# A change to a kernel

A Trainium2 kernel in raw Bass. Each change is traced through the code before it is run; then its result is given, and at the end why.

## The inputs

From the reference program:

~~~python
kernel_name = 'mk_gnn_preln_d2_gnn_r32_c69fe7'
~~~

The reference program's inputs, by name, type and shape:

~~~text
x: float32 [3125, 64]
src: int32 [103125]
dst: int32 [103125]
edge_weight: float32 [103125]
L0_gnn_W: float32 [64, 128]
L0_gnn_bn_gamma: float32 [64]
L0_gnn_bn_beta: float32 [64]
L0_gnn_bn_mean: float32 [64]
L0_gnn_bn_var: float32 [64]
L1_gnn_manifold_weights: float32 [11]
~~~

## The kernel

This version passes the check below. Parts that the changes do not touch are left out, as marked.

~~~python
from contextlib import ExitStack
import concourse.bass as bass
from concourse import mybir
F32 = mybir.dt.float32
F16 = mybir.dt.float16
I32 = mybir.dt.int32
I16 = mybir.dt.int16
ALU = mybir.AluOpType
ACT = mybir.ActivationFunctionType
AX = mybir.AxisListType
N = 3125
C = 64
P = 125
NJ = N // P
E = 103125
T = E // P
G = 11
SLOTS = 3
NG = T // G
BODY = NG // SLOTS
OH = 3
CHUNK = 500
BPC = CHUNK // P
CHUNKS = [(c * CHUNK, min(CHUNK, N - c * CHUNK)) for c in range(-(-N // CHUNK))]
NC = len(CHUNKS)
LAYERS = 10
UJ = 5
NQ = NJ // UJ
RESIDENT = (1, 4)
STREAMED = (NC - 1) * (NQ - len(RESIDENT))
RING = 3
LN_EPS = 1e-5
BN_EPS = 1e-5
NORM_EPS = 1e-8
W_UP = 512.0
RSQRT_MAGIC = float(0x5F3759DF)
A_HI = 2.0 ** -11
H_UP = 4096.0
UNSCALE = 1.0 / (W_UP * A_HI * H_UP)
def gnn_kernel(nc, x_d, src_d, dst_d, ew_d, w_d, gamma_d, beta_d, mean_d, var_d, mix_d, out_d):
    p_d = nc.dram_tensor("p_rows", (N, C), F32, kind="Internal").ap()
    q_d = nc.dram_tensor("q_rows", (N, C), F32, kind="Internal").ap()
    key_d = nc.dram_tensor("key_rows", (T, P), F32, kind="Internal").ap()
    adj_d = nc.dram_tensor("adjacency", (N * N + P, 1), F32, kind="Internal").ap()
    adj_rows = adj_d[0:N * N, :].rearrange("(j p d) o -> p j (d o)", p=P, d=N)
    split_d = nc.dram_tensor("split_units", (STREAMED, P, UJ * 2 * CHUNK), F16, kind="Internal").ap()
    ctx = ExitStack()
    with ctx:
        def sb(name, shape, dt):
            return ctx.enter_context(nc.sbuf_tensor(name, shape, dt))
        def sem(name):
            return ctx.enter_context(nc.semaphore(name))
        ps = [ctx.enter_context(nc.psum_tensor(f"bank{b}", [128, 512], F32)) for b in range(8)]
# ... lines 54 to 56 left out
        hh_all = sb("hh_all", [P, 4, NJ, 2 * C], F16)
        hh = [[hh_all[:, 2 * a + s] for s in range(2)] for a in range(2)]
        stage0 = sb("stage0", [P, UJ * CHUNK], F32)
        UNIT = UJ * 2 * CHUNK
        LAST = NJ * 2 * P
        n_res = (NC - 1) * len(RESIDENT)
        ARENA = (n_res + RING) * UNIT + LAST
        arena = sb("arena", [P, ARENA], F16)
# ... lines 65 to 69 left out
        at = [0]
        def carve(shape, dt):
            n = 1
            for s in shape:
                n *= s
            halves = n if dt in (F16, I16) else 2 * n
            at[0] += at[0] % 2
            v = arena[:, at[0]:at[0] + halves]
            at[0] += halves
            assert at[0] <= ARENA
            v = v if dt == F16 else v.bitcast(dt)
            if len(shape) == 2:
                v = v.rearrange("p (a b) -> p a b", b=shape[1])
            return v
        src_i = carve([T], I32)
        dst_i = carve([T], I32)
        w_up = carve([T], F32)
        src_f = carve([T], F32)
        key_f = carve([T], F32)
        to_spare = carve([T], F32)
        iota16 = carve([N + 1], I16)
        onehot = [carve([N + 1], F16) for _ in range(OH)]
        ident = carve([P], F32)
        before = carve([P], F32)
        iota_sq = carve([P], I32)
        spare_i = carve([1], I32)
        keyrow = [carve([G, P], F32) for _ in range(SLOTS)]
        equal = carve([G, P], F32)
        repeat = [carve([G, P], F32) for _ in range(SLOTS)]
        count = carve([G], F32)
        shift = carve([G], F32)
        src_x = [carve([G], I32) for _ in range(SLOTS)]
        dst_x = [carve([G], I32) for _ in range(SLOTS)]
        adj_x = [carve([G], I32) for _ in range(SLOTS)]
        src_c = [carve([G], F32) for _ in range(SLOTS)]
        w_c = [carve([G], F32) for _ in range(SLOTS)]
        w_sum = [carve([G], F32) for _ in range(SLOTS)]
        gathers_at = at[0]
        p_g = [carve([G, C], F32) for _ in range(SLOTS)]
        q_g = [carve([G, C], F32) for _ in range(SLOTS)]
        norm_s = arena[:, gathers_at:gathers_at + 2 * NJ * C].bitcast(F32).rearrange("p (j c) -> p j c", c=C)
        assert at[0] >= gathers_at + 2 * NJ * C
        messages_at = at[0]
        pre = [carve([G, C], F32) for _ in range(SLOTS)]
        msg = [carve([G, C], F32) for _ in range(SLOTS)]
        h0t = arena[:, messages_at:messages_at + 2 * N].bitcast(F32)
        assert at[0] >= messages_at + 2 * N
        msg16 = [carve([G, 2 * C], F16) for _ in range(SLOTS)]
        key_t = carve([G, P], F32)
        zeros = carve([N], F32)
        zeros16 = carve([128 + CHUNK], F16)
        norm_c = carve([NJ, C], F32)
        pq = hh_all[:, 0:2].rearrange("p a j c -> p (a j c)").bitcast(F32).rearrange("p (j c) -> p j c", c=2 * C)
        w_nat = carve([2 * C], F32)
# ... lines 124 to 129 left out
        stat = [sb(f"stat{k}", [P, NJ], F32) for k in range(4)]
# ... lines 131 to 138 left out
        edges_loaded, x_loaded, bn_loaded, mix_loaded, w_loaded = (
            sem(n) for n in ("edges_loaded", "x_loaded", "bn_loaded", "mix_loaded", "w_loaded"))
        iotas_ready, ident_ready, zeros_ready = sem("iotas_ready"), sem("ident_ready"), sem("zeros_ready")
        zero_filled = sem("zero_filled")
        key_ready, key_turned, key_t_copied, key_stored = (
            sem("key_ready"), sem("key_turned"), sem("key_t_copied"), sem("key_stored"))
        h0_ready, h0_turned, h0t_copied = sem("h0_ready"), sem("h0_turned"), sem("h0t_copied")
        w_turned, w_folded, pq_made, pq_ready, pq_stored = (
            sem("w_turned"), sem("w_folded"), sem("pq_made"), sem("pq_ready"), sem("pq_stored"))
        dve_step = sem("dve_step")
        keyrow_loaded = [sem(f"keyrow_loaded{s}") for s in range(SLOTS)]
        gathered = [sem(f"gathered{s}") for s in range(SLOTS)]
        keyrow_free, tiles_begun, groups_begun, repeat_ready, repeat_summed, prep_ready = (
            sem("keyrow_free"), sem("tiles_begun"), sem("groups_begun"), sem("repeat_ready"), sem("repeat_summed"), sem("prep_ready"))
        scattered = sem("scattered")
        pre_ready, msg_hi_ready, msg_ready = sem("pre_ready"), sem("msg_hi_ready"), sem("msg_ready")
        msg_done = sem("msg_done")
# ... lines 156 to 178 left out
        SPLITS = [(c, q, UJ * q, UJ) for c, q in units] + [(NC - 1, 0, 0, 20), (NC - 1, 1, 20, 5)]
        def split_out(c, q):
            if c == NC - 1:
                return last_adj[:, 20 * q:20 + 5 * q]
            return res[resident_of[c, q]] if (c, q) in resident_of else ring[streamed_of[c, q] % 2]
        @block.sync
        def _(sp):
            for dram, tile in ((src_d, src_i), (dst_d, dst_i), (ew_d, w_up)):
                sp.dma_start(tile, dram.rearrange("(p t) -> p t", t=T)).then_inc(edges_loaded, 16)
            sp.dma_start(z_acc[:], x_d.rearrange("(j p) c -> p j c", p=P)).then_inc(x_loaded, 16)
            sp.dma_start(w_nat[0:C, :], w_d).then_inc(w_loaded, 16)
            for k, dram in enumerate((gamma_d, beta_d, mean_d, var_d)):
                sp.dma_start(bn[:, k, :], dram.partition_broadcast(P)).then_inc(bn_loaded, 16)
            sp.dma_start(mix[:], mix_d.partition_broadcast(P)).then_inc(mix_loaded, 16)
            sp.wait_ge(key_t_copied, 3)
            sp.dma_start(key_d.rearrange("(a q) p -> q a p", q=T // G), key_t[0:T // G]).then_inc(key_stored, 16)
            sp.wait_ge(pq_ready, 1)
            sp.dma_start(p_d.rearrange("(j p) c -> p j c", p=P), pq[:, :, 0:C]).then_inc(pq_stored, 16)
            sp.dma_start(q_d.rearrange("(j p) c -> p j c", p=P), pq[:, :, C:2 * C]).then_inc(pq_stored, 16)
            sp.wait_ge(zeros_ready, 1)
            for j in range(NJ):
                sp.dma_start(adj_rows[:, j, :], zeros).then_inc(zero_filled, 16)
            sp.wait_ge(key_stored, 16)
            key_flat = key_d.rearrange("t p -> (t p)")
            with sp.Fori(0, BODY) as i:
                for s in range(SLOTS):
                    sp.wait_ge(keyrow_free, i * SLOTS + (s + 1))
                    sp.dma_start(keyrow[s].rearrange("p a b -> p (a b)"),
                                 key_flat[bass.ds((i * SLOTS + s) * (G * P), G * P)].partition_broadcast(P)
                                 ).then_inc(keyrow_loaded[s], 16)
            sp.wait_ge(scattered, 16 * T + 16)
            sp.wait_ge(hh_ready, NC)
            for k, (c, q, j0, nj) in enumerate(SPLITS):
                d0, nd = CHUNKS[c]
                if k >= 2:
                    sp.wait_ge(stage_free, k - 1)
                sp.dma_start(stage[k % 2][:, 0:nj * nd].rearrange("p (j d) -> p j d", d=nd),
                             adj_rows[:, j0:j0 + nj, d0:d0 + nd]).then_inc(adj_loaded[k % 2], 16)
# ... lines 217 to 227 left out
        def _(pool):
            nc.gpsimd.iota(iota16, pattern=[[1, N + 1]], base=0, channel_multiplier=0).then_inc(iotas_ready, 1)
            nc.gpsimd.iota(iota_sq, pattern=[[1, P]], base=0, channel_multiplier=-1).then_inc(iotas_ready, 1)
            nc.gpsimd.iota(spare_i, pattern=[[1, 1]], base=N * N, channel_multiplier=1).then_inc(iotas_ready, 1)
            nc.gpsimd.iota(iota_fold, pattern=[[1, C]], base=0, channel_multiplier=-1).then_inc(iotas_ready, 1)
            pool.sem_inc(tiles_begun, 2 * G)
            pool.wait_ge(zeros_ready, 1)
            nc.gpsimd.dma_start(adj_d[N * N:N * N + P, :], zeros[:, 0:1]).then_inc(scattered, 16)
            pool.wait_ge(pq_stored, 32)
            pool.wait_ge(zero_filled, 16 * NJ)
            def group(i, s):
                pool.wait_ge(prep_ready, i * SLOTS + (s + 1))
                pool.sem_inc(groups_begun, 1)
                for k in range(G):
                    t = i * (SLOTS * G) + (s * G + k)
                    nc.gpsimd.indirect_dma_start(
                        out=p_g[s][:, k, :], out_offset=None, in_=p_d,
                        in_offset=bass.IndirectOffsetOnAxis(ap=src_x[s][:, k:k + 1], axis=0)).then_inc(gathered[s], 16)
                    nc.gpsimd.indirect_dma_start(
                        out=q_g[s][:, k, :], out_offset=None, in_=q_d,
                        in_offset=bass.IndirectOffsetOnAxis(ap=dst_x[s][:, k:k + 1], axis=0)).then_inc(gathered[s], 16)
                    pool.wait_ge(scattered, t * 16 + 16)
                    pool.sem_inc(tiles_begun, 1)
                    nc.gpsimd.indirect_dma_start(
                        out=adj_d, out_offset=bass.IndirectOffsetOnAxis(ap=adj_x[s][:, k:k + 1], axis=0),
                        in_=w_sum[s][:, k:k + 1], in_offset=None, compute_op=ALU.add).then_inc(scattered, 16)
            with nc.gpsimd.Fori(0, BODY) as i:
                for s in range(SLOTS):
                    group(i, s)
        @block.scalar
        def _(act):
            def message(i, s):
                act.wait_ge(pre_ready, i * SLOTS + (s + 1))
                nc.scalar.activation(msg[s], pre[s], ACT.Silu).then_inc(msg_done, 1)
                act.wait_ge(msg_done, i * SLOTS + (s + 1))
                nc.scalar.activation(msg16[s][:, :, 0:C], msg[s], ACT.Copy).then_inc(msg_hi_ready, 1)
            with nc.scalar.Fori(0, BODY) as i:
                for s in range(SLOTS):
                    message(i, s)
            act.wait_ge(out0_ready, 1)
            for c, (d0, nd) in enumerate(CHUNKS):
                if c >= 2:
                    act.wait_ge(out0_turned, c - 1)
                nc.scalar.activation(halves_sb[c % 2][:, 0:nd], ps[c][:, 0:nd], ACT.Copy).then_inc(out0_copied, 1)
            act.wait_ge(h1_ready, 1)
# ... lines 273 to 311 left out
        def _(dve):
            done = [0]
            def link(ins):
                done[0] += 1
                ins.then_inc(dve_step, 1)
                dve.wait_ge(dve_step, done[0])
# ... lines 318 to 344 left out
            nc.vector.tensor_scalar(before, iota_sq, 0.0, None, ALU.is_lt)
# ... lines 346 to 348 left out
            dve.sem_inc(ident_ready, 1)
            dve.wait_ge(edges_loaded, 48)
            link(nc.vector.tensor_copy(src_f, src_i))
            link(nc.vector.scalar_tensor_tensor(out=key_f, in0=src_f, scalar=float(N), in1=dst_i,
                                                op0=ALU.mult, op1=ALU.add))
            dve.sem_inc(key_ready, 1)
            link(nc.vector.tensor_scalar(w_up, w_up, W_UP, None, ALU.mult))
            link(nc.vector.tensor_copy(stat[0][:, 0:1], spare_i))
            link(nc.vector.tensor_scalar(to_spare, key_f, -1.0, stat[0][:, 0:1], ALU.mult, ALU.add))
            for k in range(3):
                na = min(4, G - 4 * k)
                dve.wait_ge(key_turned, k + 1)
                nc.vector.tensor_copy(key_t[0:T // G, 4 * k:4 * k + na, :],
                                      ps[k][0:T // G, 0:na * P].rearrange("q (a p) -> q a p", p=P)
                                      ).then_inc(key_t_copied, 1)
# ... lines 364 to 385 left out
            dve.sem_inc(pq_ready, 1)
            PREP, USE = 9, 1
            base0 = done[0]
            def prep(g, slot_turn, s, step0):
                step = [0]
                def did(ins):
                    step[0] += 1
                    ins.then_inc(dve_step, 1)
                    dve.wait_ge(dve_step, step0 + step[0])
                cols = bass.ds(g * G, G)
                dve.wait_ge(tiles_begun, g * G + 1)
                did(nc.vector.tensor_copy(w_c[s], w_up[:, cols]))
                dve.wait_ge(keyrow_loaded[s], slot_turn * 16 + 16)
                did(nc.vector.tensor_tensor(equal, keyrow[s], key_f[:, cols].unsqueeze(2).to_broadcast([P, G, P]),
                                            ALU.is_equal))
                dve.sem_inc(keyrow_free, 1)
                did(nc.vector.tensor_tensor(repeat[s], equal, before.unsqueeze(1).to_broadcast([P, G, P]), ALU.mult))
                dve.sem_inc(repeat_ready, 1)
                did(nc.vector.tensor_reduce(out=count, in_=repeat[s], axis=AX.X, op=ALU.add))
                did(nc.vector.scalar_tensor_tensor(out=shift, in0=count, scalar=1.0, in1=to_spare[:, cols],
                                                   op0=ALU.min, op1=ALU.mult))
                nc.vector.tensor_copy(src_x[s], src_i[:, cols])
                nc.vector.tensor_copy(dst_x[s], dst_i[:, cols])
                did(nc.vector.tensor_copy(src_c[s], src_f[:, cols]))
                did(nc.vector.tensor_tensor(adj_x[s], shift, key_f[:, cols], ALU.add))
                dve.wait_ge(repeat_summed, g + 1)
                did(nc.vector.tensor_tensor(w_sum[s], w_c[s], ps[7][0:P, 0:G], ALU.add))
                dve.sem_inc(prep_ready, 1)
                assert step[0] == PREP - 1
            def use(g, slot_turn, s, step0):
                dve.wait_ge(gathered[s], slot_turn * (32 * G) + 32 * G)
                nc.vector.tensor_tensor(pre[s], p_g[s], q_g[s], ALU.add).then_inc(pre_ready, 1)
                for k in range(G):
                    t = g * G + k
                    if k == OH:
                        dve.wait_ge(msg_hi_ready, g + 1)
                        nc.vector.tensor_tensor(msg16[s][:, :, C:2 * C], msg[s], msg16[s][:, :, 0:C],
                                                ALU.subtract).then_inc(msg_ready, 1)
                    dve.wait_ge(onehot_free, t + 1)
                    nc.vector.tensor_scalar(onehot[(s * G + k) % OH], iota16, src_c[s][:, k:k + 1], None,
                                            ALU.is_equal).then_inc(onehot_ready, 1)
            S = PREP - 1
            prep(0, 0, 0, base0)
# ... lines 429 to 466 left out
            STEPS = 17
# ... lines 468 to 477 left out
                        def did(ins):
                            step[0] += 1
                            ins.then_inc(dve_step, 1)
                            dve.wait_ge(dve_step, i * (2 * NC * STEPS) + (base1 + kk * STEPS + step[0]))
# ... lines 482 to 512 left out
        def _(pe):
            pe.wait_ge(ident_ready, 1)
            pe.wait_ge(key_ready, 1)
            for k in range(3):
                for a in range(4 * k, min(4 * k + 4, G)):
                    last = nc.tensor.transpose(ps[k][0:T // G, (a % 4) * P:(a % 4 + 1) * P],
                                               key_f[:, a * (T // G):(a + 1) * (T // G)], ident)
                last.then_inc(key_turned, 1)
            pe.wait_ge(w_loaded, 16)
            for h in range(2):
                last = nc.tensor.transpose(ps[3][0:C, h * C:(h + 1) * C], w_nat[0:C, h * C:(h + 1) * C],
# ... lines 524 to 547 left out
            def sum_repeats(g, s):
                pe.wait_ge(repeat_ready, g + 1)
                for k in range(G):
                    last = nc.tensor.matmul(ps[7][0:P, k:k + 1], repeat[s][:, k, :], w_c[s][:, k:k + 1],
                                            start=True, stop=True)
                last.then_inc(repeat_summed, 1)
            def add_messages(g, s):
                pe.wait_ge(msg_ready, g + 1)
                for k in range(G):
                    pe.wait_ge(onehot_ready, g * G + (k + 1))
                    for c, (d0, nd) in enumerate(CHUNKS):
                        last = nc.tensor.matmul(ps[c][:, 0:nd], msg16[s][:, k, :],
                                                onehot[(s * G + k) % OH][:, d0:d0 + nd], start=False, stop=False)
                    last.then_inc(onehot_free, 1)
            sum_repeats(0, 0)
            with nc.tensor.Fori(0, BODY - 1) as i:
                for s in range(SLOTS):
                    sum_repeats(i * SLOTS + (s + 1), (s + 1) % SLOTS)
                    add_messages(i * SLOTS + s, s)
            for s in range(SLOTS):
                g = (BODY - 1) * SLOTS + s
                if g + 1 < NG:
                    sum_repeats(g + 1, (s + 1) % SLOTS)
                add_messages(g, s)
            for c, (d0, nd) in enumerate(CHUNKS):
                last = nc.tensor.matmul(ps[c][:, 0:nd], zeros16[:, 0:128], zeros16[:, 128:128 + nd],
                                        start=False, stop=True)
            last.then_inc(out0_ready, 1)
            for c, (d0, nd) in enumerate(CHUNKS):
                pe.wait_ge(out0_copied, c + 1)
# ... lines 578 to 583 left out
            def turn(c, k, b):
                pe.wait_ge(bank_free, k + (NC + 1))
                for u in range(CHUNKS[c][1] // P):
                    last = nc.tensor.matmul(ps[TURN[c]][0:P, u * C:(u + 1) * C], halves_sb[b][:, u * P:(u + 1) * P],
                                            fold[:], start=True, stop=True)
                last.then_inc(turned, 1)
            with nc.tensor.Fori(0, LAYERS // 2) as i:
                for half in range(2):
                    for c, (d0, nd) in enumerate(CHUNKS):
# ... lines 593 to 595 left out
                        for j in range(NJ):
# ... lines 597 to 615 left out
                            if j == 12 and c > 0:
                                turn(c - 1, k - 1, (kk - 1) % 2)
                        last.then_inc(product_ready, 1)
                    turn(NC - 1, k, kk % 2)
ACC = [0, 1, 2, 0, 1, 2, 3]
TURN = [4, 5, 6, 4, 5, 6, 7]
_INS = ['x', 'src', 'dst', 'edge_weight', 'L0_gnn_W', 'L0_gnn_bn_gamma', 'L0_gnn_bn_beta', 'L0_gnn_bn_mean',
        'L0_gnn_bn_var', 'L1_gnn_manifold_weights']
def kernel(**inputs):
# ... lines 625 to 630 left out
    for name in _INS:
        a = _np.ascontiguousarray(inputs[name])
        arrays[f"in_{name}_dram"] = a
        args.append(nc.dram_tensor(f"in_{name}_dram", a.shape, _mybir.dt.from_np(a.dtype), kind="ExternalInput").ap())
    args.append(nc.dram_tensor("out_0_dram", (N, C), _mybir.dt.float32, kind="ExternalOutput").ap())
# ... lines 636 to 639 left out
~~~

## The check

Each version is built for the chip and then run in the instruction-level simulator with its race detector on. The run must end, and the outputs must be finite and agree with the reference within bounds. A version can fail by a data race, a semaphore race, a deadlock, NaN or inf, wrong values, a read of memory that it has not written, or a refusal by the build. The simulator fills memory that was never written with NaN and refuses most reads of bytes that still belong to an earlier tile.

## Change 1, to the kernel above

~~~diff
--- before.py
+++ after.py
@@ -19,6 +19,12 @@
 NG = T // G
 BODY = NG // SLOTS
 OH = 3
+BUNDLES = [tuple(range(k, min(k + 2, G))) for k in range(0, G, 2)]
+NB = len(BUNDLES)
+PIECES = [(0, 6), (6, G)]
+WINDOW = P
+TROWS = T // G
+Q_UP = 256.0
 CHUNK = 500
 BPC = CHUNK // P
 CHUNKS = [(c * CHUNK, min(CHUNK, N - c * CHUNK)) for c in range(-(-N // CHUNK))]
@@ -39,9 +45,10 @@
 UNSCALE = 1.0 / (W_UP * A_HI * H_UP)
 def gnn_kernel(nc, x_d, src_d, dst_d, ew_d, w_d, gamma_d, beta_d, mean_d, var_d, mix_d, out_d):
     p_d = nc.dram_tensor("p_rows", (N, C), F32, kind="Internal").ap()
-    q_d = nc.dram_tensor("q_rows", (N, C), F32, kind="Internal").ap()
+    q_d = nc.dram_tensor("q_rows", (N + 1, C), F32, kind="Internal").ap()
+    q16_d = nc.dram_tensor("q_halves", (N, 2 * C), F16, kind="Internal").ap()
     key_d = nc.dram_tensor("key_rows", (T, P), F32, kind="Internal").ap()
-    adj_d = nc.dram_tensor("adjacency", (N * N + P, 1), F32, kind="Internal").ap()
+    adj_d = nc.dram_tensor("adjacency", (N * N + 2 * P, 1), F32, kind="Internal").ap()
     adj_rows = adj_d[0:N * N, :].rearrange("(j p d) o -> p j (d o)", p=P, d=N)
     split_d = nc.dram_tensor("split_units", (STREAMED, P, UJ * 2 * CHUNK), F16, kind="Internal").ap()
     ctx = ExitStack()
@@ -81,45 +88,62 @@
             if len(shape) == 2:
                 v = v.rearrange("p (a b) -> p a b", b=shape[1])
             return v
-        src_i = carve([T], I32)
-        dst_i = carve([T], I32)
+        src_f = carve([T], F32)
+        dst_f = carve([T], F32)
         w_up = carve([T], F32)
-        src_f = carve([T], F32)
         key_f = carve([T], F32)
         to_spare = carve([T], F32)
+        in_window = carve([T], F32)
+        cols = carve([T], F32)
+        q_index = carve([T], I32)
+        w16 = carve([T, 2], F16)
+        window_node = carve([NG], F32)
+        first_node = carve([NG], F32)
+        first_i = carve([NG], I32)
+        outside = carve([NG], I32)
         iota16 = carve([N + 1], I16)
         onehot = [carve([N + 1], F16) for _ in range(OH)]
         ident = carve([P], F32)
-        before = carve([P], F32)
+        ones = carve([P], F32)
+        before = carve([2, P], F16)
         iota_sq = carve([P], I32)
         spare_i = carve([1], I32)
+        spare_f = carve([1], F32)
+        row_f = carve([1], F32)
+        rows_at = at[0]
         keyrow = [carve([G, P], F32) for _ in range(SLOTS)]
-        equal = carve([G, P], F32)
-        repeat = [carve([G, P], F32) for _ in range(SLOTS)]
+        dstrow = [carve([G, P], I32) for _ in range(SLOTS)]
+        rows = [arena[:, rows_at + k * 2 * G * P:rows_at + (k + 1) * 2 * G * P].bitcast(F32)
+                .rearrange("p (a b) -> p a b", b=P) for k in range(6)]
+        src_row_i, dst_row_i, w_row, src_row, dst_row, key_row = rows
+        src_row_i, dst_row_i = src_row_i.bitcast(I32), dst_row_i.bitcast(I32)
+        pick_dst = [carve([G, P], F16) for _ in range(SLOTS)]
+        REP = sum((2 * len(b) - 1) * P for b in BUNDLES)
+        repeat = [carve([REP], F16) for _ in range(SLOTS)]
         count = carve([G], F32)
         shift = carve([G], F32)
         src_x = [carve([G], I32) for _ in range(SLOTS)]
-        dst_x = [carve([G], I32) for _ in range(SLOTS)]
+        q_x = carve([G], I32)
         adj_x = [carve([G], I32) for _ in range(SLOTS)]
         src_c = [carve([G], F32) for _ in range(SLOTS)]
-        w_c = [carve([G], F32) for _ in range(SLOTS)]
+        key_c = carve([G], F32)
+        node_c = carve([1], F32)
+        w16_c = [carve([G, 2], F16) for _ in range(SLOTS)]
+        later = [carve([2 * G], F32) for _ in range(SLOTS)]
         w_sum = [carve([G], F32) for _ in range(SLOTS)]
+        q_window = [carve([2 * C], F16) for _ in range(SLOTS)]
         gathers_at = at[0]
         p_g = [carve([G, C], F32) for _ in range(SLOTS)]
-        q_g = [carve([G, C], F32) for _ in range(SLOTS)]
+        msg = [carve([G, C], F32) for _ in range(SLOTS)]
         norm_s = arena[:, gathers_at:gathers_at + 2 * NJ * C].bitcast(F32).rearrange("p (j c) -> p j c", c=C)
-        assert at[0] >= gathers_at + 2 * NJ * C
-        messages_at = at[0]
-        pre = [carve([G, C], F32) for _ in range(SLOTS)]
-        msg = [carve([G, C], F32) for _ in range(SLOTS)]
-        h0t = arena[:, messages_at:messages_at + 2 * N].bitcast(F32)
-        assert at[0] >= messages_at + 2 * N
+        h0t = arena[:, gathers_at:gathers_at + 2 * N].bitcast(F32)
+        assert at[0] >= gathers_at + 2 * N
         msg16 = [carve([G, 2 * C], F16) for _ in range(SLOTS)]
-        key_t = carve([G, P], F32)
         zeros = carve([N], F32)
         zeros16 = carve([128 + CHUNK], F16)
         norm_c = carve([NJ, C], F32)
         pq = hh_all[:, 0:2].rearrange("p a j c -> p (a j c)").bitcast(F32).rearrange("p (j c) -> p j c", c=2 * C)
+        q16 = hh_all[:, 2]
         w_nat = carve([2 * C], F32)
         w_t = carve([2 * C], F32)
         w_fold = carve([2 * C], F32)
@@ -140,16 +164,20 @@
             sem(n) for n in ("edges_loaded", "x_loaded", "bn_loaded", "mix_loaded", "w_loaded"))
         iotas_ready, ident_ready, zeros_ready = sem("iotas_ready"), sem("ident_ready"), sem("zeros_ready")
         zero_filled = sem("zero_filled")
-        key_ready, key_turned, key_t_copied, key_stored = (
-            sem("key_ready"), sem("key_turned"), sem("key_t_copied"), sem("key_stored"))
+        key_ready, rows_turned, columns_copied, columns_ready, key_stored = (
+            sem(n) for n in ("key_ready", "rows_turned", "columns_copied", "columns_ready", "key_stored"))
+        firsts_ready, firsts_spread, inside_ready, inside_summed, windows_ready = (
+            sem(n) for n in ("firsts_ready", "firsts_spread", "inside_ready", "inside_summed", "windows_ready"))
+        window_made, window_out = sem("window_made"), sem("window_out")
+        q_ready, q_step, q_landed = sem("q_ready"), sem("q_step"), sem("q_landed")
         h0_ready, h0_turned, h0t_copied = sem("h0_ready"), sem("h0_turned"), sem("h0t_copied")
         w_turned, w_folded, pq_made, pq_ready, pq_stored = (
             sem("w_turned"), sem("w_folded"), sem("pq_made"), sem("pq_ready"), sem("pq_stored"))
         dve_step = sem("dve_step")
         keyrow_loaded = [sem(f"keyrow_loaded{s}") for s in range(SLOTS)]
         gathered = [sem(f"gathered{s}") for s in range(SLOTS)]
-        keyrow_free, tiles_begun, groups_begun, repeat_ready, repeat_summed, prep_ready = (
-            sem("keyrow_free"), sem("tiles_begun"), sem("groups_begun"), sem("repeat_ready"), sem("repeat_summed"), sem("prep_ready"))
+        keyrow_free, bundles_begun, groups_begun, repeat_ready, repeat_out, prep_ready = (
+            sem("keyrow_free"), sem("bundles_begun"), sem("groups_begun"), sem("repeat_ready"), sem("repeat_out"), sem("prep_ready"))
         scattered = sem("scattered")
         pre_ready, msg_hi_ready, msg_ready = sem("pre_ready"), sem("msg_hi_ready"), sem("msg_ready")
         msg_done = sem("msg_done")
@@ -183,29 +211,40 @@
             return res[resident_of[c, q]] if (c, q) in resident_of else ring[streamed_of[c, q] % 2]
         @block.sync
         def _(sp):
-            for dram, tile in ((src_d, src_i), (dst_d, dst_i), (ew_d, w_up)):
-                sp.dma_start(tile, dram.rearrange("(p t) -> p t", t=T)).then_inc(edges_loaded, 16)
             sp.dma_start(z_acc[:], x_d.rearrange("(j p) c -> p j c", p=P)).then_inc(x_loaded, 16)
+            for dram, tile in ((src_d, src_row_i), (dst_d, dst_row_i), (ew_d, w_row)):
+                sp.dma_start(tile[0:TROWS], dram.rearrange("(a q p) -> q a p", q=TROWS, p=P)
+                             ).then_inc(edges_loaded, 16)
             sp.dma_start(w_nat[0:C, :], w_d).then_inc(w_loaded, 16)
             for k, dram in enumerate((gamma_d, beta_d, mean_d, var_d)):
                 sp.dma_start(bn[:, k, :], dram.partition_broadcast(P)).then_inc(bn_loaded, 16)
             sp.dma_start(mix[:], mix_d.partition_broadcast(P)).then_inc(mix_loaded, 16)
-            sp.wait_ge(key_t_copied, 3)
-            sp.dma_start(key_d.rearrange("(a q) p -> q a p", q=T // G), key_t[0:T // G]).then_inc(key_stored, 16)
+            sp.wait_ge(key_ready, 1)
+            sp.dma_start(key_d.rearrange("(a q) p -> q a p", q=TROWS), key_row[0:TROWS]).then_inc(key_stored, 16)
             sp.wait_ge(pq_ready, 1)
             sp.dma_start(p_d.rearrange("(j p) c -> p j c", p=P), pq[:, :, 0:C]).then_inc(pq_stored, 16)
-            sp.dma_start(q_d.rearrange("(j p) c -> p j c", p=P), pq[:, :, C:2 * C]).then_inc(pq_stored, 16)
+            sp.dma_start(q_d[0:N, :].rearrange("(j p) c -> p j c", p=P), pq[:, :, C:2 * C]).then_inc(pq_stored, 16)
             sp.wait_ge(zeros_ready, 1)
-            for j in range(NJ):
-                sp.dma_start(adj_rows[:, j, :], zeros).then_inc(zero_filled, 16)
+            sp.dma_start(q_d[N:N + 1, :], zeros[0:1, 0:C]).then_inc(pq_stored, 16)
+            sp.dma_start(q16_d.rearrange("(j p) c -> p j c", p=P), q16).then_inc(pq_stored, 16)
+            sp.wait_ge(pq_stored, 64)
             sp.wait_ge(key_stored, 16)
+            sp.wait_ge(columns_ready, 1)
+            sp.wait_ge(windows_ready, 1)
             key_flat = key_d.rearrange("t p -> (t p)")
             with sp.Fori(0, BODY) as i:
                 for s in range(SLOTS):
-                    sp.wait_ge(keyrow_free, i * SLOTS + (s + 1))
+                    g = i * SLOTS + s
+                    node = sp.value_load(first_i[0:1, bass.ds(g, 1)], min_val=0, max_val=N - WINDOW)
+                    sp.wait_ge(keyrow_free, g + 1)
                     sp.dma_start(keyrow[s].rearrange("p a b -> p (a b)"),
-                                 key_flat[bass.ds((i * SLOTS + s) * (G * P), G * P)].partition_broadcast(P)
+                                 key_flat[bass.ds(g * (G * P), G * P)].partition_broadcast(P)
                                  ).then_inc(keyrow_loaded[s], 16)
+                    sp.dma_start(dstrow[s].rearrange("p a b -> p (a b)"),
+                                 dst_d[bass.ds(g * (G * P), G * P)].partition_broadcast(P)
+                                 ).then_inc(keyrow_loaded[s], 16)
+                    sp.wait_ge(window_out, g * 2 + 2)
+                    sp.dma_start(q_window[s], q16_d[bass.ds(node, WINDOW), :]).then_inc(keyrow_loaded[s], 16)
             sp.wait_ge(scattered, 16 * T + 16)
             sp.wait_ge(hh_ready, NC)
             for k, (c, q, j0, nj) in enumerate(SPLITS):
@@ -230,40 +269,80 @@
             nc.gpsimd.iota(iota_sq, pattern=[[1, P]], base=0, channel_multiplier=-1).then_inc(iotas_ready, 1)
             nc.gpsimd.iota(spare_i, pattern=[[1, 1]], base=N * N, channel_multiplier=1).then_inc(iotas_ready, 1)
             nc.gpsimd.iota(iota_fold, pattern=[[1, C]], base=0, channel_multiplier=-1).then_inc(iotas_ready, 1)
-            pool.sem_inc(tiles_begun, 2 * G)
+            pool.sem_inc(bundles_begun, 2 * NB)
             pool.wait_ge(zeros_ready, 1)
-            nc.gpsimd.dma_start(adj_d[N * N:N * N + P, :], zeros[:, 0:1]).then_inc(scattered, 16)
-            pool.wait_ge(pq_stored, 32)
+            nc.gpsimd.dma_start(adj_d[N * N:N * N + 2 * P, :].rearrange("(p a) o -> p (a o)", a=2), zeros[:, 0:2]
+                                ).then_inc(scattered, 16)
+            pool.wait_ge(pq_stored, 64)
+            pool.wait_ge(windows_ready, 1)
             pool.wait_ge(zero_filled, 16 * NJ)
             def group(i, s):
                 pool.wait_ge(prep_ready, i * SLOTS + (s + 1))
                 pool.sem_inc(groups_begun, 1)
-                for k in range(G):
-                    t = i * (SLOTS * G) + (s * G + k)
-                    nc.gpsimd.indirect_dma_start(
-                        out=p_g[s][:, k, :], out_offset=None, in_=p_d,
-                        in_offset=bass.IndirectOffsetOnAxis(ap=src_x[s][:, k:k + 1], axis=0)).then_inc(gathered[s], 16)
-                    nc.gpsimd.indirect_dma_start(
-                        out=q_g[s][:, k, :], out_offset=None, in_=q_d,
-                        in_offset=bass.IndirectOffsetOnAxis(ap=dst_x[s][:, k:k + 1], axis=0)).then_inc(gathered[s], 16)
-                    pool.wait_ge(scattered, t * 16 + 16)
-                    pool.sem_inc(tiles_begun, 1)
-                    nc.gpsimd.indirect_dma_start(
-                        out=adj_d, out_offset=bass.IndirectOffsetOnAxis(ap=adj_x[s][:, k:k + 1], axis=0),
-                        in_=w_sum[s][:, k:k + 1], in_offset=None, compute_op=ALU.add).then_inc(scattered, 16)
+                for bundle in BUNDLES:
+                    for k in bundle:
+                        nc.gpsimd.indirect_dma_start(
+                            out=p_g[s][:, k, :], out_offset=None, in_=p_d,
+                            in_offset=bass.IndirectOffsetOnAxis(ap=src_x[s][:, k:k + 1], axis=0)
+                        ).then_inc(gathered[s], 16)
+                    pool.wait_ge(scattered, i * (SLOTS * G * 16) + (s * G + bundle[0]) * 16 + 16)
+                    pool.sem_inc(bundles_begun, 1)
+                    for k in bundle:
+                        nc.gpsimd.indirect_dma_start(
+                            out=adj_d, out_offset=bass.IndirectOffsetOnAxis(ap=adj_x[s][:, k:k + 1], axis=0),
+                            in_=w_sum[s][:, k:k + 1], in_offset=None, compute_op=ALU.add).then_inc(scattered, 16)
+                g = i * SLOTS + s
+                some_outside = pool.value_load(outside[0:1, bass.ds(g, 1)], min_val=0, max_val=G * P)
+                with pool.If(some_outside > 0):
+                    nc.gpsimd.tensor_copy(q_x, q_index[:, bass.ds(g * G, G)]).then_inc(q_step, 1)
+                    pool.wait_ge(q_step, 1)
+                    pool.sem_clear(q_step)
+                    pool.wait_ge(gathered[s], i * (16 * G) + 16 * G)
+                    pool.sem_inc(groups_begun, 1)
+                    for k in range(G):
+                        nc.gpsimd.indirect_dma_start(
+                            out=p_g[s][:, k, :], out_offset=None, in_=q_d,
+                            in_offset=bass.IndirectOffsetOnAxis(ap=q_x[:, k:k + 1], axis=0),
+                            compute_op=ALU.add).then_inc(q_landed, 16)
+                    pool.wait_ge(q_landed, 16 * G)
+                    pool.sem_clear(q_landed)
+                pool.sem_inc(q_ready, 1)
             with nc.gpsimd.Fori(0, BODY) as i:
                 for s in range(SLOTS):
                     group(i, s)
         @block.scalar
         def _(act):
-            def message(i, s):
-                act.wait_ge(pre_ready, i * SLOTS + (s + 1))
-                nc.scalar.activation(msg[s], pre[s], ACT.Silu).then_inc(msg_done, 1)
-                act.wait_ge(msg_done, i * SLOTS + (s + 1))
+            act.sem_inc(window_out, 2 * SLOTS)
+            act.wait_ge(zeros_ready, 1)
+            for j in range(NJ):
+                nc.scalar.dma_start(adj_rows[:, j, :], zeros).then_inc(zero_filled, 16)
+            def window_rows(g, s, piece):
+                k0, k1 = PIECES[piece]
+                act.wait_ge(window_made, g * 2 + (piece + 1))
+                if piece == 0:
+                    nc.scalar.activation(later[s], ps[7][0:P, REP_AT:REP_AT + 2 * G], ACT.Copy).then_inc(repeat_out, 1)
+                nc.scalar.activation(msg[s][:, k0:k1, :],
+                                     ps[7][0:P, 0:(k1 - k0) * C].rearrange("p (k c) -> p k c", c=C),
+                                     ACT.Copy, scale=1.0 / Q_UP).then_inc(window_out, 1)
+            def message(g, s):
+                act.wait_ge(pre_ready, g + 1)
+                nc.scalar.activation(msg[s], msg[s], ACT.Silu).then_inc(msg_done, 1)
+                act.wait_ge(msg_done, g + 1)
                 nc.scalar.activation(msg16[s][:, :, 0:C], msg[s], ACT.Copy).then_inc(msg_hi_ready, 1)
-            with nc.scalar.Fori(0, BODY) as i:
+            window_rows(0, 0, 0)
+            window_rows(0, 0, 1)
+            with nc.scalar.Fori(0, BODY - 1) as i:
                 for s in range(SLOTS):
-                    message(i, s)
+                    window_rows(i * SLOTS + (s + 1), (s + 1) % SLOTS, 0)
+                    message(i * SLOTS + s, s)
+                    window_rows(i * SLOTS + (s + 1), (s + 1) % SLOTS, 1)
+            for s in range(SLOTS):
+                g = (BODY - 1) * SLOTS + s
+                if g + 1 < NG:
+                    window_rows(g + 1, (s + 1) % SLOTS, 0)
+                message(g, s)
+                if g + 1 < NG:
+                    window_rows(g + 1, (s + 1) % SLOTS, 1)
             act.wait_ge(out0_ready, 1)
             for c, (d0, nd) in enumerate(CHUNKS):
                 if c >= 2:
@@ -342,25 +421,57 @@
             layernorm_relu(z_acc[:], norm_c, norm_s).then_inc(h0_ready, 1)
             dve.wait_ge(iotas_ready, 4)
             link(nc.vector.tensor_scalar(ident, iota_sq, 0.0, None, ALU.is_equal))
-            nc.vector.tensor_scalar(before, iota_sq, 0.0, None, ALU.is_lt)
+            nc.vector.memset(ones, 1.0)
+            nc.vector.memset(before[:, 0, :], 1.0)
+            nc.vector.tensor_scalar(before[:, 1, :], iota_sq, 0.0, None, ALU.is_lt)
+            link(nc.vector.tensor_copy(spare_f, spare_i))
+            nc.vector.tensor_scalar(row_f, spare_f, -float(N * N), None, ALU.add)
             nc.vector.tensor_scalar(fold_b, iota_fold, -float(C), None, ALU.is_equal)
             link(nc.vector.tensor_scalar(fold[:], iota_fold, 0.0, None, ALU.is_equal))
             link(nc.vector.tensor_tensor(fold[:], fold[:], fold_b, ALU.add))
             dve.sem_inc(ident_ready, 1)
             dve.wait_ge(edges_loaded, 48)
-            link(nc.vector.tensor_copy(src_f, src_i))
-            link(nc.vector.scalar_tensor_tensor(out=key_f, in0=src_f, scalar=float(N), in1=dst_i,
+            nc.vector.tensor_copy(dst_row[0:TROWS], dst_row_i[0:TROWS])
+            link(nc.vector.tensor_copy(src_row[0:TROWS], src_row_i[0:TROWS]))
+            link(nc.vector.scalar_tensor_tensor(
+                out=key_row[0:TROWS].rearrange("q a p -> q (a p)"),
+                in0=src_row[0:TROWS].rearrange("q a p -> q (a p)"), scalar=float(N),
+                in1=dst_row[0:TROWS].rearrange("q a p -> q (a p)"), op0=ALU.mult, op1=ALU.add))
+            dve.sem_inc(key_ready, 1)
+            for n, column in enumerate((src_f, dst_f, w_up)):
+                for half, (a0, a1) in enumerate(((0, 6), (6, G))):
+                    dve.wait_ge(rows_turned, 2 * n + half + 1)
+                    nc.vector.tensor_copy(column[:, a0 * TROWS:a1 * TROWS],
+                                          ps[2 * (n % 2) + half][0:P, 0:(a1 - a0) * TROWS]
+                                          ).then_inc(columns_copied, 1)
+            dve.wait_ge(columns_copied, 6)
+            link(nc.vector.scalar_tensor_tensor(out=key_f, in0=src_f, scalar=float(N), in1=dst_f,
                                                 op0=ALU.mult, op1=ALU.add))
-            dve.sem_inc(key_ready, 1)
+            dve.sem_inc(columns_ready, 1)
             link(nc.vector.tensor_scalar(w_up, w_up, W_UP, None, ALU.mult))
-            link(nc.vector.tensor_copy(stat[0][:, 0:1], spare_i))
-            link(nc.vector.tensor_scalar(to_spare, key_f, -1.0, stat[0][:, 0:1], ALU.mult, ALU.add))
-            for k in range(3):
-                na = min(4, G - 4 * k)
-                dve.wait_ge(key_turned, k + 1)
-                nc.vector.tensor_copy(key_t[0:T // G, 4 * k:4 * k + na, :],
-                                      ps[k][0:T // G, 0:na * P].rearrange("q (a p) -> q a p", p=P)
-                                      ).then_inc(key_t_copied, 1)
+            link(nc.vector.tensor_copy(w16[:, :, 0], w_up))
+            link(nc.vector.tensor_tensor(w16[:, :, 1], w_up, w16[:, :, 0], ALU.subtract))
+            link(nc.vector.tensor_scalar(to_spare, key_f, -1.0, spare_f, ALU.mult, ALU.add))
+            second = to_spare.rearrange("p (g k) -> p g k", k=G)[:, :, 1:G:2]
+            link(nc.vector.tensor_scalar(second, second, float(P), None, ALU.add))
+            dve.wait_ge(firsts_spread, 1)
+            link(nc.vector.tensor_scalar(first_node, ps[4][0:P, 0:NG], float(N - WINDOW), None, ALU.min))
+            nc.vector.tensor_copy(first_i, first_node)
+            nc.vector.tensor_scalar(window_node, first_node, row_f, None, ALU.add)
+            grouped = (lambda v: v.rearrange("p (g k) -> p g k", k=G))
+            link(nc.vector.tensor_tensor(grouped(cols), grouped(dst_f),
+                                         first_node.unsqueeze(2).to_broadcast([P, NG, G]), ALU.subtract))
+            link(nc.vector.tensor_scalar(in_window, cols, 0.0, None, ALU.is_ge))
+            link(nc.vector.scalar_tensor_tensor(out=in_window, in0=cols, scalar=float(WINDOW), in1=in_window,
+                                                op0=ALU.is_lt, op1=ALU.mult))
+            link(nc.vector.tensor_scalar(cols, dst_f, -1.0, float(N), ALU.mult, ALU.add))
+            link(nc.vector.tensor_tensor(cols, cols, in_window, ALU.mult))
+            link(nc.vector.tensor_tensor(q_index, cols, dst_f, ALU.add))
+            link(nc.vector.tensor_reduce(out=first_node, in_=grouped(in_window), axis=AX.X, op=ALU.add))
+            dve.sem_inc(inside_ready, 1)
+            dve.wait_ge(inside_summed, 1)
+            link(nc.vector.tensor_scalar(outside, ps[5][0:P, 0:NG], -1.0, float(G * P), ALU.mult, ALU.add))
+            dve.sem_inc(windows_ready, 1)
             dve.wait_ge(bn_loaded, 64)
             link(nc.vector.tensor_scalar(bias, bn[:, 3, :], BN_EPS, None, ALU.add))
             rsqrt(link, inv, bn[:, 3, :], bias)
@@ -383,8 +494,11 @@
                                         bias.unsqueeze(1).to_broadcast([P, nj, C]), ALU.add)
                 link(nc.vector.tensor_copy(pq[:, d0 // P:d0 // P + nj, C:2 * C], got[:, :, C:2 * C]))
                 dve.sem_inc(pq_copied, 1)
+            link(nc.vector.tensor_scalar(q16[:, :, 0:C], pq[:, :, C:2 * C], Q_UP, None, ALU.mult))
+            link(nc.vector.scalar_tensor_tensor(out=q16[:, :, C:2 * C], in0=pq[:, :, C:2 * C], scalar=Q_UP,
+                                                in1=q16[:, :, 0:C], op0=ALU.mult, op1=ALU.subtract))
             dve.sem_inc(pq_ready, 1)
-            PREP, USE = 9, 1
+            STEPS0 = 6
             base0 = done[0]
             def prep(g, slot_turn, s, step0):
                 step = [0]
@@ -392,29 +506,41 @@
                     step[0] += 1
                     ins.then_inc(dve_step, 1)
                     dve.wait_ge(dve_step, step0 + step[0])
-                cols = bass.ds(g * G, G)
-                dve.wait_ge(tiles_begun, g * G + 1)
-                did(nc.vector.tensor_copy(w_c[s], w_up[:, cols]))
-                dve.wait_ge(keyrow_loaded[s], slot_turn * 16 + 16)
-                did(nc.vector.tensor_tensor(equal, keyrow[s], key_f[:, cols].unsqueeze(2).to_broadcast([P, G, P]),
-                                            ALU.is_equal))
+                own = bass.ds(g * G, G)
+                dve.wait_ge(bundles_begun, g * NB + 1)
+                nc.vector.tensor_copy(w16_c[s], w16[:, own, :])
+                nc.vector.tensor_copy(src_x[s], src_f[:, own])
+                nc.vector.tensor_copy(src_c[s], src_f[:, own])
+                nc.vector.tensor_copy(node_c, window_node[:, bass.ds(g, 1)])
+                did(nc.vector.tensor_copy(key_c, key_f[:, own]))
+                dve.wait_ge(keyrow_loaded[s], slot_turn * 48 + 48)
+                at = 0
+                for bundle in BUNDLES:
+                    for n, k in enumerate(bundle):
+                        w = (n + 1) * P
+                        nc.vector.scalar_tensor_tensor(
+                            out=repeat[s][:, at:at + w],
+                            in0=keyrow[s][:, bundle[0]:k + 1, :].rearrange("p a b -> p (a b)"),
+                            scalar=key_c[:, k:k + 1],
+                            in1=before[:, 1 - n:2, :].rearrange("p a b -> p (a b)"),
+                            op0=ALU.is_equal, op1=ALU.mult, accum_out=count[:, k:k + 1])
+                        at += w
+                did(nc.vector.tensor_scalar(pick_dst[s], dstrow[s], node_c, None, ALU.is_equal))
                 dve.sem_inc(keyrow_free, 1)
-                did(nc.vector.tensor_tensor(repeat[s], equal, before.unsqueeze(1).to_broadcast([P, G, P]), ALU.mult))
                 dve.sem_inc(repeat_ready, 1)
-                did(nc.vector.tensor_reduce(out=count, in_=repeat[s], axis=AX.X, op=ALU.add))
-                did(nc.vector.scalar_tensor_tensor(out=shift, in0=count, scalar=1.0, in1=to_spare[:, cols],
+                did(nc.vector.scalar_tensor_tensor(out=shift, in0=count, scalar=1.0, in1=to_spare[:, own],
                                                    op0=ALU.min, op1=ALU.mult))
-                nc.vector.tensor_copy(src_x[s], src_i[:, cols])
-                nc.vector.tensor_copy(dst_x[s], dst_i[:, cols])
-                did(nc.vector.tensor_copy(src_c[s], src_f[:, cols]))
-                did(nc.vector.tensor_tensor(adj_x[s], shift, key_f[:, cols], ALU.add))
-                dve.wait_ge(repeat_summed, g + 1)
-                did(nc.vector.tensor_tensor(w_sum[s], w_c[s], ps[7][0:P, 0:G], ALU.add))
+                did(nc.vector.tensor_tensor(adj_x[s], shift, key_f[:, own], ALU.add))
+                dve.wait_ge(repeat_out, g + 1)
+                did(nc.vector.tensor_reduce(out=shift, in_=later[s].rearrange("p (k h) -> p k h", h=2), axis=AX.X, op=ALU.add))
+                did(nc.vector.tensor_tensor(w_sum[s], w_up[:, own], shift, ALU.add))
                 dve.sem_inc(prep_ready, 1)
-                assert step[0] == PREP - 1
+                assert step[0] == STEPS0
             def use(g, slot_turn, s, step0):
-                dve.wait_ge(gathered[s], slot_turn * (32 * G) + 32 * G)
-                nc.vector.tensor_tensor(pre[s], p_g[s], q_g[s], ALU.add).then_inc(pre_ready, 1)
+                dve.wait_ge(gathered[s], slot_turn * (16 * G) + 16 * G)
+                dve.wait_ge(q_ready, g + 1)
+                dve.wait_ge(window_out, g * 2 + (2 + 2 * SLOTS))
+                nc.vector.tensor_tensor(msg[s], p_g[s], msg[s], ALU.add).then_inc(pre_ready, 1)
                 for k in range(G):
                     t = g * G + k
                     if k == OH:
@@ -424,7 +550,7 @@
                     dve.wait_ge(onehot_free, t + 1)
                     nc.vector.tensor_scalar(onehot[(s * G + k) % OH], iota16, src_c[s][:, k:k + 1], None,
                                             ALU.is_equal).then_inc(onehot_ready, 1)
-            S = PREP - 1
+            S = STEPS0
             prep(0, 0, 0, base0)
             with nc.vector.Fori(0, BODY - 1) as i:
                 for s in range(SLOTS):
@@ -513,11 +639,20 @@
         def _(pe):
             pe.wait_ge(ident_ready, 1)
             pe.wait_ge(key_ready, 1)
-            for k in range(3):
-                for a in range(4 * k, min(4 * k + 4, G)):
-                    last = nc.tensor.transpose(ps[k][0:T // G, (a % 4) * P:(a % 4 + 1) * P],
-                                               key_f[:, a * (T // G):(a + 1) * (T // G)], ident)
-                last.then_inc(key_turned, 1)
+            for n, row in enumerate((src_row, dst_row, w_row)):
+                for half, (a0, a1) in enumerate(((0, 6), (6, G))):
+                    if n == 2:
+                        pe.wait_ge(columns_copied, half + 1)
+                    for a in range(a0, a1):
+                        last = nc.tensor.transpose(ps[2 * (n % 2) + half][0:P, (a - a0) * TROWS:(a - a0 + 1) * TROWS],
+                                                   row[0:TROWS, a, :], ident[0:TROWS, 0:TROWS])
+                    last.then_inc(rows_turned, 1)
+            pe.wait_ge(columns_ready, 1)
+            nc.tensor.matmul(ps[4][0:P, 0:NG], ones[0:1, :], dst_f[0:1, 0:T:G], start=True,
+                             stop=True).then_inc(firsts_spread, 1)
+            pe.wait_ge(inside_ready, 1)
+            nc.tensor.matmul(ps[5][0:P, 0:NG], ones, first_node, start=True, stop=True).then_inc(inside_summed, 1)
+            pe.wait_ge(windows_ready, 1)
             pe.wait_ge(w_loaded, 16)
             for h in range(2):
                 last = nc.tensor.transpose(ps[3][0:C, h * C:(h + 1) * C], w_nat[0:C, h * C:(h + 1) * C],
@@ -547,28 +682,55 @@
             pe.sem_inc(onehot_free, OH)
             def sum_repeats(g, s):
                 pe.wait_ge(repeat_ready, g + 1)
-                for k in range(G):
-                    last = nc.tensor.matmul(ps[7][0:P, k:k + 1], repeat[s][:, k, :], w_c[s][:, k:k + 1],
-                                            start=True, stop=True)
-                last.then_inc(repeat_summed, 1)
-            def add_messages(g, s):
+                at = 0
+                for bundle in BUNDLES:
+                    starts = []
+                    for n in range(len(bundle)):
+                        starts.append(at)
+                        at += (n + 1) * P
+                    for m, k in enumerate(bundle):
+                        for n in range(m, len(bundle)):
+                            nc.tensor.matmul(
+                                ps[7][0:P, REP_AT + 2 * k:REP_AT + 2 * k + 2],
+                                repeat[s][:, starts[n] + m * P:starts[n] + (m + 1) * P],
+                                w16_c[s][:, bundle[n], :], start=(n == m), stop=(n == len(bundle) - 1))
+            def window_rows(g, s, piece):
+                k0, k1 = PIECES[piece]
+                for k in range(k0, k1):
+                    for h in range(2):
+                        last = nc.tensor.matmul(ps[7][0:P, (k - k0) * C:(k - k0 + 1) * C], pick_dst[s][:, k, :],
+                                                q_window[s][:, h * C:(h + 1) * C], start=(h == 0), stop=(h == 1))
+                last.then_inc(window_made, 1)
+            def second_piece(g, s):
+                pe.wait_ge(window_out, g * 2 + (1 + 2 * SLOTS))
+                window_rows(g, s, 1)
+            def add_messages(g, s, tiles):
                 pe.wait_ge(msg_ready, g + 1)
-                for k in range(G):
+                for k in tiles:
                     pe.wait_ge(onehot_ready, g * G + (k + 1))
                     for c, (d0, nd) in enumerate(CHUNKS):
                         last = nc.tensor.matmul(ps[c][:, 0:nd], msg16[s][:, k, :],
                                                 onehot[(s * G + k) % OH][:, d0:d0 + nd], start=False, stop=False)
                     last.then_inc(onehot_free, 1)
+            def group(g, s, last_group):
+                n = (s + 1) % SLOTS
+                if not last_group:
+                    pe.wait_ge(window_out, g * 2 + (2 + 2 * SLOTS))
+                    sum_repeats(g + 1, n)
+                    window_rows(g + 1, n, 0)
+                add_messages(g, s, range(0, 6))
+                if not last_group:
+                    second_piece(g + 1, n)
+                add_messages(g, s, range(6, G))
             sum_repeats(0, 0)
+            window_rows(0, 0, 0)
+            second_piece(0, 0)
             with nc.tensor.Fori(0, BODY - 1) as i:
                 for s in range(SLOTS):
-                    sum_repeats(i * SLOTS + (s + 1), (s + 1) % SLOTS)
-                    add_messages(i * SLOTS + s, s)
+                    group(i * SLOTS + s, s, False)
             for s in range(SLOTS):
                 g = (BODY - 1) * SLOTS + s
-                if g + 1 < NG:
-                    sum_repeats(g + 1, (s + 1) % SLOTS)
-                add_messages(g, s)
+                group(g, s, g + 1 == NG)
             for c, (d0, nd) in enumerate(CHUNKS):
                 last = nc.tensor.matmul(ps[c][:, 0:nd], zeros16[:, 0:128], zeros16[:, 128:128 + nd],
                                         start=False, stop=True)
@@ -617,6 +779,7 @@
                                 turn(c - 1, k - 1, (kk - 1) % 2)
                         last.then_inc(product_ready, 1)
                     turn(NC - 1, k, kk % 2)
+REP_AT = 400
 ACC = [0, 1, 2, 0, 1, 2, 3]
 TURN = [4, 5, 6, 4, 5, 6, 7]
 _INS = ['x', 'src', 'dst', 'edge_weight', 'L0_gnn_W', 'L0_gnn_bn_gamma', 'L0_gnn_bn_beta', 'L0_gnn_bn_mean',
~~~

### Trace

1. The hunks in order.
 - Constants: BUNDLES (5 pairs and one single, NB=6), PIECES, WINDOW=125, TROWS=75, Q_UP.
 - DRAM: q_d gains row N, q16_d is new, adj_d has 2P spare rows.
 - Arena carves: edge columns, `rows` laid over keyrow/dstrow, F16 repeat/pick_dst, h0t and norm_s both at gathers_at, q16 in hh_all[:,2].
 - Semaphores: new set for columns, windows, q and bundles.
 - SP: edge loads by row, five stores, a loop with value_load and three loads per group.
 - Pool: bundled scatters, an If with accumulating gathers.
 - ACT: zero fill, window_rows, in-place Silu.
 - DVE: column setup, q16, new prep/use with STEPS0=6.
 - PE: row transposes, two setup matmuls, sum_repeats and window_rows in bank 7.

2. Arena space. ARENA = 15·5000+6250 = 81250 halves. The printed carves give 28960 at rows_at, 45460 after dstrow, 49588 after padded pick_dst, 55588 after repeat (REP=16·125=2000), 56524 at gathers_at, 64972 after msg, 69196 after msg16, 75446 after zeros, 79274 after norm_c, 79530 after w_nat. The old sum there was 77050. w_t and w_fold take it to 80042; the remaining carves are partly left out, so the total cannot be formed. 1208 halves remain. If iota_fold, fold_b, bn, inv and bias are carved there, 1024 more halves give 81066, which fits narrowly.

3. Aliases. h0t takes 6250 halves from gathers_at, norm_s 3200 of the same. The layernorm finishes with h0_ready before h0t is filled; whether its result lies in norm_c is in left-out code. h0t covers p_g and part of msg. Pool writes p_g after `pool.wait_ge(pq_stored, 64)`; ACT writes msg after window_made, which PE signals after its own projection matmuls. Those overlaps are ordered.
 `rows[0..5]` are keyrow[0..2] and dstrow[0..2]. SP's first load waits pq_stored 64, key_stored 16, columns_ready and windows_ready, so DVE, PE and the key store have all finished with the rows.

4. Edge columns. Row q, block a, element p is edge (75a+q)·125+p; the transpose places it at column 75a+q, partition p, so t=75a+q. key_d uses `(a q) p`, the same order, and the flat reads of key_flat and dst_d cover tiles 11g..11g+10. Banks are 0,1 then 2,3 then 0,1; PE waits columns_copied 1 and 2 for the last two, and 6·75=450 columns fit. DVE waits rows_turned 1..6. Counts agree.

5. Windows. `dst_f[0:1, 0:T:G]` is 75 values; K=1 matmul broadcasts them to ps[4]. first_node = min(dst, 3000); first_i is copied before first_node is reused by the reduce, both on DVE, and the linked steps between them wait for later DVE instructions, which covers the copy. q_index becomes (N−dst)·in_window+dst, so inside edges use zero row N and outside edges use dst. Row N is stored from zeros before pq_stored reaches 64. value_load on SP and Pool follows windows_ready. q_window takes rows node..node+124, at most 3124.

6. keyrow_loaded: three DMAs of 16 per turn, wait 48·turn+48. Can the next turn fill the count early? No: its loads wait keyrow_free, raised after DVE passed the 48. The initial keyrow_free credit is in left-out lines. q_window reuse: window_out starts at 6; for g=3 SP waits 8, reached when both pieces of group 0 are out of bank 7, hence after PE read q_window[0].

7. Bundles. For a pair, repeat holds P columns for k0, then 2P for k1; at advances 125, 375, ... to 2000. PE for m=0 adds starts[0] with w of k0 and starts[1] with w of k1; m=1 uses starts[1]+125. Does a start flag destroy an open sum? The Trainium skill says a first matmul clears bits for the whole bank in its quadrants, but each group's second matmul follows its first immediately, so no partial sum is interrupted. window_rows does h=0 then h=1 likewise. Columns 0..383 and 400..421 are disjoint.

8. Two scatters in flight. Could they name one row? A tile-k1 edge equal to any k0 edge has count>0 because before[:,0] is ones, so it goes to N²+P+p; k0 repeats go to N²+p. Non-repeats are unique within the bundle. The next bundle waits scattered 16·t+16 for all earlier tiles: bundle (2,3) of group 0 waits 48. The skill warns that accumulates on the same bytes lose additions; here bytes differ. A detector judging adj_d as a whole would object; real indices do not. accum_out must be a sum; the skill says nothing about that operand's operator.

9. Bank 7 between PE and ACT. For g=0: PE waits window_out 8 (both pieces of 0 out), runs sum_repeats(1) and piece 0; ACT waits window_made 3, copies later then piece 0, window_out 9; second_piece(1) waits 9. In the group phase DVE no longer reads ps[7]. The last group skips the next-group calls on PE and ACT alike.

10. Cycles. The prep/use order in the DVE loop is partly left out; taking prep(g+1) then use(g): prep(1) waits repeat_out 2, from ACT after PE piece 0 of group 1, which needs window_out 8 and, through sum_repeats(1), repeat_ready 2, raised by prep(1) before its repeat_out wait. PE takes tiles 0..5, second_piece with window_out 9 already met, then 6..10. ACT does window_rows(1,0) first, then message(0), then window_rows(1,1). Each wait is met by earlier work, and a middle group repeats this shift.

11. Slot reuse. prep(g) waits bundles_begun 6g+1, that is the first bundle of g−2 begun, so g−3's scatters are complete; adj_x and w_sum are free. use(g−3) had already waited gathered and window_out, freeing src_x, pick_dst, repeat and w16_c. msg[s] is rewritten by ACT only after repeat_ready(g), issued after use(g−3) subtracted. The six did calls match STEPS0: key_c, pick_dst, shift, adj_x, reduce, w_sum. count is finished before shift because the pick_dst wait follows the accumulating instructions.

12. If block. q_x is copied, q_step waited and cleared; gathered[s] waits 176(i+1) before the add into p_g; q_landed 176 is waited before clear, so neither q_x nor p_g is read early. q_ready rises once per group outside the If. The additional groups_begun increment has no printed wait. DVE adds p_g only after q_ready g+1.

13. Numerics. w_up and q are split into F16 halves, about 22 bits. Keys stay below 9765875 < 2^24, exact in fp32. Silu in place is followed by msg_done before msg16.

14. No fault is established. The riskiest access is the unordered pair of accumulating scatters, closed by the ones in before[:,0] and by `float(P)` in second. Left-out carves and detector granularity on adj_d remain. The forecast is a pass.

Verdict before the run: it passes the check (chance of passing: 73 in 100).

### Result

The version passed the check.

## Why change 1 passed

A near version failed with a data race:

~~~text
PsumBankConflict: PSUM bank conflict (core 0): DVE READ(bank7) and the earlier PE WRITE(bank7) both use PSUM bank 7, partitions 0-31, and nothing orders them: the earlier instruction is PE instruction #122 and engine DVE is only synchronized with PE instructions through #110.
Prior Instruction I-3658 :  PE Matmult out=[dt.float32@bank7_set+320:[[512, 125], [1, 64]]] in=[dt.float16@arena_set+56072:[[81250, 125], [1, 64]], dt.float16@arena_set+46085:[[81250, 125], [1, 125]]] start_tensor_calc=False stop_tensor_calc=True tile_size=(128, 128) tile_position=(0, 0)  update:S[window_made]++1
[cut]
~~~

From that version to this one (the hunks that bear on the fault; one other is left out):

~~~diff
--- before.py
+++ after.py
@@ -130,4 +130,5 @@
         node_c = carve([1], F32)
         w16_c = [carve([G, 2], F16) for _ in range(SLOTS)]
+        later = [carve([2 * G], F32) for _ in range(SLOTS)]
         w_sum = [carve([G], F32) for _ in range(SLOTS)]
         q_window = [carve([2 * C], F16) for _ in range(SLOTS)]
@@ -319,4 +320,6 @@
                 k0, k1 = PIECES[piece]
                 act.wait_ge(window_made, g * 2 + (piece + 1))
+                if piece == 0:
+                    nc.scalar.activation(later[s], ps[7][0:P, REP_AT:REP_AT + 2 * G], ACT.Copy).then_inc(repeat_out, 1)
                 nc.scalar.activation(msg[s][:, k0:k1, :],
                                      ps[7][0:P, 0:(k1 - k0) * C].rearrange("p (k c) -> p k c", c=C),
@@ -529,7 +532,6 @@
                                                    op0=ALU.min, op1=ALU.mult))
                 did(nc.vector.tensor_tensor(adj_x[s], shift, key_f[:, own], ALU.add))
-                dve.wait_ge(repeat_summed, g + 1)
-                later = ps[7][0:P, REP_AT:REP_AT + 2 * G].rearrange("p (k h) -> p k h", h=2)
-                did(nc.vector.tensor_reduce(out=shift, in_=later, axis=AX.X, op=ALU.add))
+                dve.wait_ge(repeat_out, g + 1)
+                did(nc.vector.tensor_reduce(out=shift, in_=later[s].rearrange("p (k h) -> p k h", h=2), axis=AX.X, op=ALU.add))
                 did(nc.vector.tensor_tensor(w_sum[s], w_up[:, own], shift, ALU.add))
                 dve.sem_inc(prep_ready, 1)
@@ -689,9 +691,8 @@
                     for m, k in enumerate(bundle):
                         for n in range(m, len(bundle)):
-                            last = nc.tensor.matmul(
+                            nc.tensor.matmul(
                                 ps[7][0:P, REP_AT + 2 * k:REP_AT + 2 * k + 2],
                                 repeat[s][:, starts[n] + m * P:starts[n] + (m + 1) * P],
                                 w16_c[s][:, bundle[n], :], start=(n == m), stop=(n == len(bundle) - 1))
-                last.then_inc(repeat_summed, 1)
             def window_rows(g, s, piece):
                 k0, k1 = PIECES[piece]
@@ -703,5 +704,4 @@
             def second_piece(g, s):
                 pe.wait_ge(window_out, g * 2 + (1 + 2 * SLOTS))
-                pe.wait_ge(prep_ready, g + 1)
                 window_rows(g, s, 1)
             def add_messages(g, s, tiles):
~~~

The easiest break was bank 7, shared by the repeat sums (columns 400..421) and the window rows (0..383).

In the near version DVE read `ps[7]` after `repeat_summed`, while PE went straight on to `window_rows` piece 0 in the same bank. The message fits. `bank7_set+320` with `window_made` is the sixth tile, 5·64, so it is the last matmul of piece 0. Its operand at 46085 = 45460+5·125 is `pick_dst[0]`. PE #122 lies 12 matmuls (6 tiles × 2 halves) after #110, which is likely the last repeat sum. The DVE instruction is not printed, but is likely the `tensor_reduce` on `later`. The removed `prep_ready` wait held back piece 1 and PE's later writes, but not piece 0 of the same group.

Here, in the printed lines of the group phase, ACT alone reads bank 7. It waits `window_made`, which follows the sums and piece 0, then copies to `later[s]` before the copy that raises `window_out`. PE's next bank-7 write waits on `window_out`. DVE waits `repeat_out` and reads SBUF.

The deciding rule is in the message and in the Trainium skill's PSUM page: two engines may not use one bank and quadrant at once, even at disjoint columns. By that page the near version would also be at risk on a chip (not run).

The trace in hindsight. The forecast was right. Step 9 decided the case with "DVE no longer reads ps[7]" and the counts 8, 3, 9 and 9, which recount. It leaves unsaid that `window_made` also covers the repeat sums. Step 14 ranked the paired scatters as riskiest, whereas the near version broke in bank 7.

The pass settles that step 2's carves fit, by the assert in `carve` as the kernel is built, and, for the simulator only, step 8's doubt about the detector on adj_d, that `accum_out` gives a count that serves here, and that step 10's waits are all met. Step 2 guessed which carves remain (80042 and 1024 recount, giving 81066). Steps 3, 6, 10 and 11 rest partly on left-out lines: the layernorm and projection, the initial `keyrow_free` credit, and the DVE loop.

To carry over. When a change puts a second result into a PSUM bank that PE keeps writing, check for every reader which wait holds PE's next write to that bank, even at disjoint columns, and not just that the reader's own data is finished.
